# A change to a kernel

A Trainium2 kernel in Tile for eight cores. Each change is traced through the code before it is run; then its result is given, and at the end why.

## The inputs

From the reference program:

~~~python
kernel_name = 'mk_adaln_d2_jaxref_r8_8f2392'
~~~

The reference program's inputs, by name, type and shape, before any split over the cores:

~~~text
L0_attn_hidden_states: bfloat16 [1, 2048, 128]
L0_attn_Wq: bfloat16 [128, 128]
L0_attn_bq: bfloat16 [128]
L0_attn_Wk: bfloat16 [128, 128]
L0_attn_bk: bfloat16 [128]
L0_attn_Wv: bfloat16 [128, 128]
L0_attn_bv: bfloat16 [128]
L0_attn_Wo: bfloat16 [128, 128]
L0_attn_bo: bfloat16 [128]
L0_ffn_Wg: bfloat16 [128, 8]
L0_ffn_bg: bfloat16 [8]
L0_ffn_W1: bfloat16 [8, 128, 512]
L0_ffn_b1: bfloat16 [8, 512]
L0_ffn_W2: bfloat16 [8, 512, 128]
L0_ffn_b2: bfloat16 [8, 128]
L0_c: bfloat16 [1, 128]
L0_wmod: bfloat16 [128, 768]
L1_attn_slope_rate: bfloat16 [8, 1, 1]
L1_attn_qkvu_w: bfloat16 [512, 128]
L1_attn_qkvu_b: bfloat16 [512]
L1_attn_out_w: bfloat16 [128, 128]
L1_attn_out_b: bfloat16 [128]
L1_attn_theta: bfloat16 [8, 1, 16]
L1_ffn_router_W: bfloat16 [128, 15]
L1_ffn_router_b: bfloat16 [15]
L1_ffn_sW1: bfloat16 [128, 128]
L1_ffn_sb1: bfloat16 [128]
L1_ffn_sW2: bfloat16 [128, 128]
L1_ffn_sb2: bfloat16 [128]
L1_ffn_eW1: bfloat16 [15, 128, 128]
L1_ffn_eb1: bfloat16 [15, 128]
L1_ffn_eW2: bfloat16 [15, 128, 128]
L1_ffn_eb2: bfloat16 [15, 128]
L1_c: bfloat16 [1, 128]
L1_wmod: bfloat16 [128, 768]
~~~

## The kernel

This version passes the check below. Parts that the changes do not touch are left out, as marked.

~~~python
import numpy as np
import concourse.bass as bass
from concourse import mybir
f32 = mybir.dt.float32
bf = mybir.dt.bfloat16
A = mybir.AluOpType
AF = mybir.ActivationFunctionType
X = mybir.AxisListType.X
G8 = [list(range(8))]
T = 2048
def input_shard_spec():
    return {}
def _coef():
    i = np.arange(128)[:, None]
    a = np.arange(16)[None, :]
    co = np.zeros((8, 2, 128, 16))
    for r in range(1, 8):
        th = 2 * np.pi * ((r * (128 * a + i)) % T) / T
        co[r, 0] = np.cos(th)
        co[r, 1] = -np.sin(th)
    co[0, 0] = (a % 2 == 0) * np.ones((128, 1))
    co[0, 1] = (a % 2 == 1) * np.ones((128, 1))
    return co
# ... lines 24 to 28 left out
        for S in range(8):
# ... lines 30 to 86 left out
def _consts():
    p = np.arange(128)
    ident = np.eye(128)
    tril = (p[:, None] <= p[None, :]).astype(np.float64)
    nrow = np.tile(np.arange(256.0)[None, :], (128, 1))
# ... lines 92 to 102 left out
def kernel(tc, ins, outs):
    nc = tc.nc
    out = outs[0]
    I = ins
    tab_d = nc.inline_tensor(_tables(), name="tab_d")
    con_d = nc.inline_tensor(_consts(), name="con_d")
    V, S, P, PE = nc.vector, nc.scalar, nc.gpsimd, nc.tensor
    SYNC = mybir.DependencyInfo(mybir.DependencyClass.Sync, mybir.DependencyReason.DATA)
    def after(a, b):
        tc.add_manual_dep(a.ins, b.ins.name, SYNC, reason="order")
    with tc.sbuf_pool(name="sb", bufs=1) as sb, tc.psum_pool(name="pp", bufs=1) as pp, tc.manual_schedule():
        def t(shape, dt=f32, name=None):
            return sb.tile(shape, dt, name=name)
        def ps(dt=f32, tag="ps"):
            return pp.tile([128, 512 if dt == f32 else 1024], dt, tag=tag, name=tag, bufs={"ps": 5, "pr": 2, "dm": 1}[tag])
        def pr(dt=f32):
            return ps(dt, "pr")
        oneb = t([128, 512], bf, "oneb")
# ... lines 121 to 131 left out
        dm = ps(tag="dm")
        def warm(n, cols=512):
            for _ in range(n):
                PE.matmul(dm[:, 0:cols], lhsT=oneb[:, 0:128], rhs=oneb[:, 0:cols], start=True, stop=True)
        def load(name, ap, shape, eng=nc.sync, dt=bf):
            w = t(shape, dt, "w_" + name)
            eng.dma_start(out=w[:], in_=ap)
            return w
        def col(n):
            return I[n].rearrange("(c o) -> c o", o=1)
        def row(n):
            return I[n].rearrange("(o c) -> o c", o=1)
# ... lines 144 to 155 left out
        NT = 64 + 512 + 512 + 516 + 512 + 512
# ... lines 157 to 175 left out
        tF = tab[:, 2116:2628].rearrange("p (k b f) -> p k b f", k=2, b=2)
        ident = con[:, 0:128]
        bmask = con[:, 128:132]
        phc = con[:, 132:133]
        ddiag = con[:, 133:325]
        tril = con[:, 325:453]
        nrow = con[:, 453:709]
        perm = con[:, 709:1221].rearrange("p (a b f) -> p a b f", a=2, b=2)
        def loads_spectrum(ev_):
            ds = [nc.sync.dma_start(out=con[:, 133:709], in_=con_d[:, 133:709]),
                  nc.sync.dma_start(out=tab[:, 1604:2116], in_=tabp[:, 1604:2116]),
                  nc.sync.dma_start(out=tab[:, 2116:2628], in_=tabp[:, 2116:2628])]
            after(ds[0], ev_)
        Wg = t([128, 8], bf, "Wg")
        bg = t([1, 8], bf, "bg")
        b1 = t([8, 512], bf, "b1")
        b2 = t([8, 128], bf, "b2")
        W1 = t([128, 8, 512], bf, "W1")
        W2 = t([128, 4, 8, 128], bf, "W2")
        qw = t([128, 4, 128], bf, "qw")
        qb = t([1, 512], bf, "qb")
        def loads_ffn0(ev_):
            W1v = I["L0_ffn_W1"].rearrange("e c h -> c e h")
            W2v = I["L0_ffn_W2"].rearrange("e (k h) c -> h k e c", k=4)
            d = nc.sync.dma_start(out=Wg[:], in_=I["L0_ffn_Wg"][:, :])
            after(d, ev_)
            nc.sync.dma_start(out=bg[:], in_=row("L0_ffn_bg"))
            nc.sync.dma_start(out=b1[:], in_=I["L0_ffn_b1"][:, :])
            nc.sync.dma_start(out=b2[:], in_=I["L0_ffn_b2"][:, :])
            nc.sync.dma_start(out=W1[:, 0:4], in_=W1v[:, 0:4])
            nc.sync.dma_start(out=W1[:, 4:8], in_=W1v[:, 4:8])
            nc.sync.dma_start(out=qw[:], in_=I["L1_attn_qkvu_w"].rearrange("(g e) c -> e g c", g=4))
            nc.sync.dma_start(out=qb[:], in_=row("L1_attn_qkvu_b"))
            for k in range(2):
                nc.sync.dma_start(out=W2[:, k], in_=W2v[:, k])
        ow = t([128, 128], bf, "ow")
        ob = t([1, 128], bf, "ob")
        rW = t([128, 15], bf, "rW")
        rb = t([1, 15], bf, "rb")
        eW1 = t([128, 16, 128], bf, "eW1")
        eW2 = t([128, 16, 128], bf, "eW2")
        eb1 = t([16, 128], bf, "eb1")
        eb2 = t([16, 128], bf, "eb2")
        def loads_l1(ev_):
# ... lines 220 to 223 left out
            nc.sync.dma_start(out=ob[:], in_=row("L1_attn_out_b"))
            nc.sync.dma_start(out=rW[:], in_=I["L1_ffn_router_W"][:, :])
            nc.sync.dma_start(out=rb[:], in_=row("L1_ffn_router_b"))
            nc.sync.dma_start(out=eb2[0:15], in_=I["L1_ffn_eb2"][:, :])
            nc.sync.dma_start(out=eb2[15:16], in_=row("L1_ffn_sb2"))
# ... lines 229 to 234 left out
            nc.sync.dma_start(out=con[:, 709:1221], in_=con_d[:, 709:1221])
        def bnt(nm):
            return t([128, 2, 6], f32, nm + "st"), t([128, 2, 2], f32, nm + "mv")
        def bnst(xin, sm_, b):
            V.bn_stats(sm_[0][:, b, :], xin[:, b, :])
        def bnag(sm_):
            for b in range(2):
                V.bn_aggr(sm_[1][:, b, :], sm_[0][:, b, :])
            return sm_[1]
        def stats(xin, nm):
            sm_ = bnt(nm)
            for b in range(2):
                bnst(xin, sm_, b)
            return bnag(sm_)
        def rstd(rr, src, eps):
            S.activation(rr[:], src, AF.Ln, bias=eps[:])
            return S.activation(rr[:], rr[:], AF.Exp, scale=-0.5)
        def zcol(zout, xin, mv, rr, b):
            V.tensor_scalar(zout[:, b, :], in0=xin[:, b, :], scalar1=mv[:, b, 0:1],
                            scalar2=rr[:, b:b + 1], op0=A.subtract, op1=A.mult)
        def exchange(dst, src, pat, kind="rearrange"):
            with tc.collective(replica_groups=G8, shared_outs=[dst], sems=1) as cc:
                (r,) = cc.sems
                inc = cc.remote_dma_broadcast_einops(dst, src, remote_sem=r, **{kind: pat})
                cc.wait_inc(r, inc, acquire=[dst])
        def hilo(dst, src):
            V.tensor_copy(dst[:, :, 0], src)
            V.tensor_tensor(dst[:, :, 1], in0=src, in1=dst[:, :, 0], op=A.subtract)
        def mod_cols(hl, wm, nm):
            pm = pr()
            for j in range(6):
                PE.matmul(pm[:, 2 * j:2 * j + 2], lhsT=wm[:, 128 * j:128 * j + 128], rhs=hl[:, 0, :], start=True, stop=True)
            mc = t([128, 6], f32, nm + "mc")
            V.tensor_reduce(mc[:], pm[:, 0:12].rearrange("p (j k) -> p j k", k=2), axis=X, op=A.add)
            mcv = mc[:].rearrange("p (a b) -> p a b", b=3)[:, :, 1]
            V.tensor_scalar(mcv, in0=mcv, scalar1=1.0, scalar2=None, op0=A.add)
            return mc
        def gate_rows_pe(hl, wm, nm):
            prw = pr()
            for n_, j in enumerate((2, 5)):
                for k in range(2):
                    PE.matmul(prw[:, 128 * n_:128 * n_ + 128], lhsT=hl[:, 0, k:k + 1].to_broadcast([128, 128]),
                              rhs=wm[:, 128 * j:128 * j + 128], start=(k == 0), stop=(k == 1))
            g = t([128, 256], f32, nm + "g")
            S.copy(g[:], prw[:, 0:256])
            return g
        def gate_rows(g, nm):
            sg = t([128, 256], f32, nm + "sg")
            ng = t([128, 256], f32, nm + "ng")
            V.tensor_scalar(sg[:], in0=g[:], scalar1=0.0, scalar2=2.0, op0=A.is_ge, op1=A.mult)
            V.tensor_scalar(ng[:], in0=g[:], scalar1=-1.0, scalar2=0.25, op0=A.mult, op1=A.max)
            V.tensor_tensor(g[:], in0=g[:], in1=ng[:], op=A.max)
            V.scalar_tensor_tensor(g[:], in0=sg[:], scalar=-1.0, in1=g[:], op0=A.add, op1=A.mult)
# ... lines 288 to 295 left out
        identb = t([128, 128], bf, "identb")
# ... lines 297 to 304 left out
        for n_, w in enumerate((Wq, Wk, Wv)):
# ... lines 306 to 320 left out
        mc0 = mod_cols(hl0, wm0, "m0")
        pg = pr()
        PE.matmul(pg[:, 0:128], lhsT=wT[:, 1, :], rhs=wT[:, 0, :], start=True, stop=True)
        GT = t([128, 128], f32, "GT")
# ... lines 325 to 328 left out
        for n_, w in enumerate((Wq, Wk, Wv)):
            PE.matmul(pb[:, 2 * n_:2 * n_ + 2], lhsT=w[:], rhs=sah[:, 0, :], start=True, stop=True)
        warm(1)
        gr0 = gate_rows_pe(hl0, wm0, "m0")
# ... lines 333 to 335 left out
        for n_, bb_ in enumerate((bq, bk, bv)):
# ... lines 337 to 377 left out
        VD = t([128, 258], f32, "VD")
# ... lines 379 to 395 left out
        U = t([128, 2], f32, "U")
# ... lines 397 to 431 left out
        MAG = 12582912.0
# ... lines 433 to 440 left out
        def top24(dst, src, w):
            V.max(dst[:, 0:8], src)
            V.match_replace(w[:, 0, :], in_to_replace=dst[:, 0:8], in_values=src, imm_value=-3e38)
            V.max(dst[:, 8:16], w[:, 0, :])
            V.match_replace(w[:, 1, :], in_to_replace=dst[:, 8:16], in_values=w[:, 0, :], imm_value=-3e38)
            V.max(dst[:, 16:24], w[:, 1, :])
        v24 = t([8, 24], f32, "v24")
        top24(v24, pT[0:8, 0:256], t([8, 2, 256], f32, "w16"))
        vx = t([8, 8, 24], f32, "vx")
        V.tensor_tensor(vx[:], in0=v24[:].unsqueeze(1).to_broadcast([8, 8, 24]),
                        in1=ddiag[0:8, :].rearrange("p (a b) -> p a b", a=8), op=A.mult)
        pF = ps()
        PE.matmul(pF[:, 0:192], lhsT=onef[0:8, :], rhs=vx[:].rearrange("p a b -> p (a b)"), start=True, stop=True)
        warm(7)
        g24 = t([128, 24], f32, "g24")
        top24(g24, pF[:, 0:192], t([128, 2, 192], f32, "wg_"))
# ... lines 457 to 462 left out
        ywh = t([128, 2, 2], bf, "ywh")
        hilo(ywh, yw[:])
        pW = ps()
        for q in range(2):
            o = slice(128 * (1 - q), 128 * (1 - q) + 128)
            for k in range(2):
                PE.matmul(pW[:, 2 * q:2 * q + 2], lhsT=tBh[:, k, o], rhs=ywh[:, k, :], start=(k == 0), stop=False)
# ... lines 470 to 473 left out
        us = t([128, 256], f32, "us")
        warm(2)
        pi = [ps(), ps()]
        for q in range(2):
            h_ = slice(128 * q, 128 * q + 128)
            V.tensor_scalar(ag[:, h_], in0=yA[:, h_], scalar1=wc[:, 0:1], scalar2=None, op0=A.mult)
            V.scalar_tensor_tensor(ag[:, h_], in0=yB[:, h_], scalar=wc[:, 1:2], in1=ag[:, h_], op0=A.mult, op1=A.add)
            for m in range(2):
                PE.matmul(pi[m][:, 0:128], lhsT=tI[:, q, m, :], rhs=ag[:, h_], start=(q == 0), stop=(q == 1))
        for m in range(2):
            S.copy(us[:, 128 * m:128 * m + 128], pi[m][:, 0:128])
        def gate_w(W, brow, mc, n, nm):
            wgm = t([128, n], f32, nm + "wgm")
            V.tensor_scalar(wgm[:], in0=W[:], scalar1=mc[:, 4:5], scalar2=None, op0=A.mult)
            sbh = t([128, 1, 2], bf, nm + "sbh")
            hilo(sbh, mc[:, 3:4])
            pgb = pr()
            for k in range(2):
                PE.matmul(pgb[0:1, 0:n], lhsT=sbh[:, 0, k:k + 1], rhs=W[:], start=(k == 0), stop=(k == 1))
            br = t([1, n], f32, nm + "br")
            V.tensor_tensor(br[:], in0=pgb[0:1, 0:n], in1=brow[:], op=A.add)
            brh = t([1, n, 2], bf, nm + "brh")
            hilo(brh, br[:])
            return wgm, brh
        Wgm, bgr = gate_w(Wg, bg, mc0, 8, "g0")
        ur = t([128, 256], f32, "ur")
        exchange(ur[:], us[:], "R (S p) f -> S (R p) f")
        xsb = t([128, 2, 128], f32, "xsb")
        V.tensor_tensor(xsb[:], in0=pbo[:, 0:128].unsqueeze(1).to_broadcast([128, 2, 128]), in1=xs[:], op=A.add)
        mc1 = mod_cols(hl1, wm1, "m1")
        gr1 = gate_rows_pe(hl1, wm1, "m1")
        V.scalar_tensor_tensor(arg[:], in0=kk_[:], scalar=-C1, in1=arg[:], op0=A.mult, op1=A.add)
        warm(4)
        wg2 = [P.tensor_tensor(W2[:, k, 2 * e2:2 * e2 + 2, :], in0=W2[:, k, 2 * e2:2 * e2 + 2, :],
                               in1=gr0[:, 128:256].unsqueeze(1).to_broadcast([128, 2, 128]), op=A.mult)
               for k in range(2) for e2 in range(4)]
        P.tensor_tensor(b2[:], in0=b2[:], in1=gr0[0:8, 128:256], op=A.mult)
        x1 = t([128, 2, 128], f32, "x1")
        mv2 = bnt("l2")
        for b in range(2):
            po = ps()
            for k in range(2):
                pol = PE.matmul(po[:, 0:128], lhsT=tF[:, k, b, :], rhs=ur[:, 128 * k:128 * k + 128], start=(k == 0), stop=(k == 1))
            V.tensor_tensor(x1[:, b, :], in0=po[:, 0:128], in1=xsb[:, b, :], op=A.add)
            bnst(x1, mv2, b)
        loads_l1(pol)
        for k in range(2, 4):
            for e2 in range(4):
                P.tensor_tensor(W2[:, k, 2 * e2:2 * e2 + 2, :], in0=W2[:, k, 2 * e2:2 * e2 + 2, :],
                                in1=gr0[:, 128:256].unsqueeze(1).to_broadcast([128, 2, 128]), op=A.mult)
        S.preload_act_table_set("natural_log_exp_and_others")
        S.activation(thes[:, 2:4], thes[:, 2:4], AF.Exp)
        S.activation(thes[:, 8:16], thes[:, 8:16], AF.Exp)
        psc = pr()
        def gate_bias(psc, b, brh, n):
            for k in range(2):
                PE.matmul(psc[:, 16 * b:16 * b + n], lhsT=oneb[0:1, 0:128], rhs=brh[:, :, k], start=(k == 0), stop=False)
        def norm_T(xin, sm_, mc, js, jc, nm, fill, want_z=True):
            mv = bnag(sm_)
            rr = t([128, 2], f32, nm + "rr")
            rstd(rr, mv[:, :, 1], eps5)
            if not want_z:
                S.preload_act_table_set("silu_and_others")
            z = t([128, 2, 128], f32, nm + "z")
            hT = t([128, 256], bf, nm + "hT")
            zT = t([128, 256], f32, nm + "zT") if want_z else None
            pz = [ps(), ps()] if want_z else [ps()]
            for b in range(2):
                zcol(z, xin, mv, rr, b)
            fill()
            if not want_z:
                for b in range(2):
                    PE.transpose(pz[0][:, 128 * b:128 * b + 128], z[:, b, :], ident)
                V.tensor_scalar(hT[:], in0=pz[0][:, 0:256], scalar1=mc[:, jc:jc + 1], scalar2=mc[:, js:js + 1], op0=A.mult, op1=A.add)
                return zT, hT
            for b in range(2):
                PE.transpose(pz[b][:, 0:128], z[:, b, :], ident)
            warm(1)
            s0, s1 = slice(0, 128), slice(128, 256)
            S.copy(zT[:, s0], pz[0][:, 0:128])
            V.tensor_copy(zT[:, s1], pz[1][:, 0:128])
            V.tensor_scalar(hT[:], in0=zT[:], scalar1=mc[:, jc:jc + 1], scalar2=mc[:, js:js + 1], op0=A.mult, op1=A.add)
            return zT, hT
        def fill2():
            warm(5)
            gate_bias(psc, 0, bgr, 8)
        z2T, h2T = norm_T(x1, mv2, mc0, 3, 4, "l2", fill2)
        for b in range(2):
            if b == 1:
                gate_bias(psc, 1, bgr, 8)
            PE.matmul(psc[:, 16 * b:16 * b + 8], lhsT=z2T[:, 128 * b:128 * b + 128], rhs=Wgm[:], start=False, stop=True)
        pac = ps(tag="dm")
        for b in range(2):
            PE.matmul(pac[:, 128 * b:128 * b + 128], lhsT=ident, rhs=x1[:, b, :], start=(b == 0), stop=False, skip_group_check=True)
        m8 = t([128, 2, 8], f32, "m8")
        oh = t([128, 2, 8], bf, "oh")
        ohf = t([128, 2, 8], f32, "ohf")
        for b in range(2):
            V.max(m8[:, b, :], psc[:, 16 * b:16 * b + 8])
        V.tensor_tensor(oh[:], in0=psc[:, 0:32].rearrange("p (b f) -> p b f", b=2)[:, :, 0:8],
                        in1=m8[:, :, 0:1].to_broadcast([128, 2, 8]), op=A.is_ge)
        pmk = [pr(bf), pr(bf)]
        for q_ in range(2):
            for e in range(4):
                for b in range(2):
                    PE.transpose(pmk[q_][:, 256 * e + 128 * b:256 * e + 128 * b + 128],
                                 oh[:, b, 4 * q_ + e:4 * q_ + e + 1].to_broadcast([128, 128]), identb[:])
        mT = t([8, 256], bf, "mT")
        pmT = ps(bf)
        for b in range(2):
            PE.transpose(pmT[0:8, 128 * b:128 * b + 128], oh[:, b, :], identb[:])
        xm = t([128, 8, 256], bf, "xm")
        mk1 = t([128, 4, 128], bf, "mk1")
        for q_ in range(4):
            V.tensor_tensor(xm[:, 2 * q_:2 * q_ + 2, :], in0=h2T[:].unsqueeze(1).to_broadcast([128, 2, 256]),
                            in1=pmk[q_ // 2][:, 512 * (q_ % 2):512 * (q_ % 2) + 512].rearrange("p (a b) -> p a b", a=2), op=A.mult)
        S.copy(mT[:], pmT[0:8, 0:256])
        S.copy(mk1[:], pmk[1][:].rearrange("p (e b f) -> p e b f", e=4, b=2)[:, :, 1])
        ph = [ps() for _ in range(4)]
        def w1(k, e):
            if e == 8:
                PE.matmul(ph[k][:, 0:256], lhsT=b1[:, 128 * k:128 * k + 128], rhs=mT[:], start=False, stop=True)
            else:
                PE.matmul(ph[k][:, 0:256], lhsT=W1[:, e, 128 * k:128 * k + 128], rhs=xm[:, e, :], start=(e == 0), stop=False)
        for e in range(6):
            for k in range(4):
                w1(k, e)
        pq = pr(bf)
        for g in range(4):
            PE.transpose(pq[:, 128 * g:128 * g + 128], qw[:, g, :], identb[:])
        po_ = pr(bf)
        PE.transpose(po_[:, 0:128], ow[:], identb[:])
        PE.transpose(po_[:, 128:144], eb1[:], identb[0:16, 0:16])
        for k in range(4):
            for e in range(6, 9):
                w1(k, e)
        gate_rows(gr1, "m1")
        V.scalar_tensor_tensor(arg[:], in0=kk_[:], scalar=-C2, in1=arg[:], op0=A.mult, op1=A.add)
        V.tensor_scalar(arg[:], in0=arg[:], scalar1=phq[:, 1:2], scalar2=3.1415925, op0=A.add, op1=A.min)
        V.tensor_scalar(arg[:], in0=arg[:], scalar1=-3.1415925, scalar2=None, op0=A.max)
        es = thes[:, 2:4]
        em1 = t([128, 8], f32, "em1")
        V.tensor_scalar(em1[:], in0=thes[:, 8:16], scalar1=-1.0, scalar2=None, op0=A.add)
        wqk = t([128, 2, 2, 4, 2, 16], bf, "wqk")
        wkvu = t([128, 384], bf, "wkvu")
        qbd = t([1, 2, 2, 4, 2, 16], bf, "qbd")
        S.copy(wkvu[:], pq[:, 128:512])
        for d in range(2):
            V.tensor_copy(wqk[:, :, :, :, d, :].rearrange("p a g h d -> p (a g h) d"), pq[:, 0:256].rearrange("p (a d) -> p a d", d=16))
            V.tensor_copy(qbd[:, :, :, :, d, :].rearrange("p a g h d -> p (a g h) d"), qb[:, 0:256].rearrange("p (a d) -> p a d", d=16))
        hr = t([128, 4, 256], bf, "hr")
        S.activation(hr[:, 0, :], ph[0][:, 0:256], AF.Relu)
        V.tensor_scalar(hr[:, 1, :], in0=ph[1][:, 0:256], scalar1=0.0, scalar2=None, op0=A.max)
        S.activation(hr[:, 2, :], ph[2][:, 0:256], AF.Relu)
        V.tensor_scalar(hr[:, 3, :], in0=ph[3][:, 0:256], scalar1=0.0, scalar2=None, op0=A.max)
        S.preload_act_table_set("silu_and_others")
        S.activation(trig[:], arg[:], AF.Sin)
        S.preload_act_table_set("natural_log_exp_and_others")
        hm = t([128, 4, 4, 128], bf, "hm")
        for k in range(4):
            V.tensor_tensor(hm[:, k], in0=hr[:, k, 128:256].unsqueeze(1).to_broadcast([128, 4, 128]), in1=mk1[:], op=A.mult)
        ohf = t([128, 2, 8], f32, "ohf")
        V.tensor_copy(ohf[:], oh[:])
        msk = t([128, 4, 2, 128], bf, "msk")
        for g in range(2):
            for h in range(4):
                P.tensor_scalar(msk[:, h, g, :], in0=tril, scalar1=em1[:, 4 * g + h:4 * g + h + 1], scalar2=1.0, op0=A.mult, op1=A.add)
        P.tensor_tensor(eb2[:], in0=eb2[:], in1=gr1[0:16, 128:256], op=A.mult)
        for n2 in range(4):
            P.tensor_tensor(eW2[:, 4 * n2:4 * n2 + 4], in0=eW2[:, 4 * n2:4 * n2 + 4],
                            in1=gr1[:, 128:256].unsqueeze(1).to_broadcast([128, 4, 128]), op=A.mult)
        x2 = t([128, 2, 128], f32, "x2")
        yms = t([128, 2, 8, 128], bf, "yms")
        for b in range(2):
            PE.matmul(pac[:, 128 * b:128 * b + 128], lhsT=mT[:, 128 * b:128 * b + 128], rhs=b2[:], start=False, stop=False, skip_group_check=True)
        def w2(py_, b, eh, k, first, last):
            PE.matmul(py_[:], lhsT=hr[:, k, 128 * b:128 * b + 128],
                      rhs=W2[:, k, 4 * eh:4 * eh + 4, :].rearrange("p a b -> p (a b)"), start=first, stop=last)
        def mask_y(py_, b, e0, n):
            V.tensor_tensor(yms[:, b, e0:e0 + n, :], in0=py_.rearrange("p (a b) -> p a b", b=128),
                            in1=ohf[:, b, e0:e0 + n].unsqueeze(2).to_broadcast([128, n, 128]), op=A.mult)
        def add_y(b, es_, last):
            for e in es_:
                PE.matmul(pac[:, 128 * b:128 * b + 128], lhsT=identb[:], rhs=yms[:, b, e, :], start=False,
                          stop=(last and e == 7), skip_group_check=True)
        pyo = [ps(), ps(), ps()]
        for n_, (b, eh) in enumerate(((0, 0), (0, 1), (1, 0))):
            for k in range(4):
                w2(pyo[n_], b, eh, k, k == 0, k == 3)
        ptr = pr(bf)
        for b in range(2):
            for g in range(2):
                PE.transpose(ptr[:, 256 * b + 128 * g:256 * b + 128 * g + 128], trig[:, g, 128 * b:128 * b + 128], identb[:])
        mask_y(pyo[0][:], 0, 0, 4)
        mask_y(pyo[1][:], 0, 4, 4)
        mask_y(pyo[2][:], 1, 0, 4)
        owT = t([128, 128], bf, "owT")
        eb1T = t([128, 16], f32, "eb1T")
        obr = t([1, 128], bf, "obr")
        V.tensor_tensor(owT[:], in0=po_[:, 0:128], in1=gr1[:, 0:128], op=A.mult)
        V.tensor_copy(eb1T[:], po_[:, 128:144])
        V.tensor_tensor(obr[:], in0=ob[:], in1=gr1[0:1, 0:128], op=A.mult)
        trigT = t([128, 2, 8, 2, 16], bf, "trigT")
        V.tensor_copy(trigT[:].rearrange("p b h c d -> p (b h c d)"), ptr[:, 0:512])
        Wrm, brr = gate_w(rW, rb, mc1, 15, "g1")
        coefS = t([128, 8, 2], f32, "coefS")
        for g in range(2):
            V.scalar_tensor_tensor(coefS[:, :, g], in0=tsm[:, 40:48], scalar=es[:, g:g + 1], in1=tsm[:, 48:56], op0=A.mult, op1=A.add)
        for k in range(3):
            for e in range(4):
                PE.matmul(pac[:, 128:256], lhsT=hm[:, k, e, :], rhs=W2[:, k, 4 + e, :], start=False, stop=False, skip_group_check=True)
        add_y(0, range(8), True)
        add_y(1, range(4), False)
        for e in range(4):
            PE.matmul(pac[:, 128:256], lhsT=hm[:, 3, e, :], rhs=W2[:, 3, 4 + e, :], start=False, stop=(e == 3), skip_group_check=True)
        S.copy(x2[:].rearrange("p a b -> p (a b)"), pac[:, 0:256])
        xc = t([128, 2, 128], f32, "xc")
        exchange(xc[:].rearrange("p a b -> p (a b)"), x2[:].rearrange("p a b -> p (a b)"), "R (S p) f -> S (R p) f")
        pqk = [ps(), ps()]
        pk = pr()
        pvu = pr()
        dm = ps(tag="dm")
        def fill3():
            warm(4)
            for b in range(2):
                PE.matmul(pk[:, 128 * b:128 * b + 128], lhsT=oneb[0:1, 0:128], rhs=qb[:, 128:256], start=(b == 0), stop=False, skip_group_check=True)
            for b in range(2):
                PE.matmul(pvu[:, 256 * b:256 * b + 256], lhsT=oneb[0:1, 0:128], rhs=qb[:, 256:512], start=(b == 0), stop=False, skip_group_check=True)
            for n_, a_ in enumerate((1, 0)):
                for g in range(2):
                    PE.matmul(pqk[n_][:, 256 * g:256 * g + 256], lhsT=qbd[:, a_, g].rearrange("p h d e -> p (h d e)"), rhs=oneb[0:1, 0:256],
                              start=(g == 0), stop=False, skip_group_check=True)
            warm(3)
        mv3 = bnt("l3")
        for b in range(2):
            bnst(xc, mv3, b)
        _, h3T = norm_T(xc, mv3, mc1, 0, 1, "l3", fill3, want_z=False)
        for b in range(2):
            PE.matmul(pk[:, 128 * b:128 * b + 128], lhsT=h3T[:, 128 * b:128 * b + 128], rhs=wkvu[:, 0:128], start=False, stop=True, skip_group_check=True)
        for b in range(2):
            PE.matmul(pvu[:, 256 * b:256 * b + 256], lhsT=h3T[:, 128 * b:128 * b + 128], rhs=wkvu[:, 128:384], start=False, stop=True, skip_group_check=True)
        for n_, a_ in enumerate((1, 0)):
            for g in range(2):
                o = pqk[n_][:, 256 * g:256 * g + 256]
                PE.matmul(o, lhsT=wqk[:, a_, g].rearrange("p h d e -> p (h d e)"), rhs=h3T[:], start=False, stop=True, skip_group_check=True)
        vb = t([128, 2, 128], bf, "vb")
        skt = t([128, 2, 128], bf, "skt")
# ... lines 721 to 727 left out
        for n_ in range(2):
# ... lines 729 to 733 left out
        def state(o, b, g, h, first, last):
            PE.matmul(o, lhsT=kt[:, b, g, 32 * h:32 * h + 32], rhs=vb[:, b, 64 * g + 16 * h:64 * g + 16 * h + 16], start=first, stop=last, skip_group_check=True)
# ... lines 736 to 748 left out
        for n_ in range(2):
# ... lines 750 to 754 left out
        for h in range(4):
            pe_ = ps()
            for g in range(2):
                for b in range(2):
# ... lines 759 to 761 left out
            if h % 2:
                S.copy(er[:, h // 2, :], pe_[:])
        def emul(h):
            src = pes[h][:] if h % 2 == 0 else er[:, h // 2, :]
            V.tensor_tensor(em[:, h], in0=src.rearrange("p (g b n) -> p g b n", g=2, b=2),
                            in1=msk[:, h].unsqueeze(2).to_broadcast([128, 2, 2, 128]), op=A.mult)
        emul(0)
        V.tensor_copy(own[:, 0, :], pst[:, 32:64])
        V.tensor_tensor(own[:, 1, :].rearrange("p (g f) -> p g f", g=2), in0=pst[:, 0:32].rearrange("p (g f) -> p g f", g=2),
                        in1=es.unsqueeze(2).to_broadcast([128, 2, 16]), op=A.mult)
        for h in range(1, 4):
            emul(h)
        for b in range(2):
            S.copy(ub[:, b, :], pvu[:, 256 * b + 128:256 * b + 256])
        sc = t([128, 8, 32], f32, "sc")
        P.tensor_tensor(sc[:].rearrange("p r (g f) -> p (r g) f", g=2), in0=sall[:].rearrange("p r (g f) -> p (r g) f", g=2),
                        in1=coefS[:].rearrange("p r g -> p (r g)").unsqueeze(2).to_broadcast([128, 16, 16]), op=A.mult)
        for n_ in (4, 2, 1):
            P.tensor_tensor(sc[:, 0:n_], in0=sc[:, 0:n_], in1=sc[:, n_:2 * n_], op=A.add)
        sfin = t([128, 2, 32], bf, "sfin")
        P.tensor_tensor(sfin[:], in0=sc[:, 0:1].to_broadcast([128, 2, 32]), in1=own[:], op=A.add)
        sbd = t([128, 4, 4, 16], bf, "sbd")
        V.tensor_tensor(sbd[:], in0=sfin[:].rearrange("p b (g f) -> p (b g) f", g=2).unsqueeze(2).to_broadcast([128, 4, 4, 16]),
                        in1=bmask.unsqueeze(1).unsqueeze(3).to_broadcast([128, 4, 4, 16]), op=A.mult)
        x3 = t([128, 2, 128], f32, "x3")
        yb = t([128, 2, 128], bf, "yb")
        ms = t([128, 2], f32, "ms")
        sq = t([128, 2, 128], f32, "sq")
        yT = t([128, 256], bf, "yT")
        pob = pr()
        PE.matmul(pob[:, 0:128], lhsT=oneb[0:1, 0:128], rhs=obr[:], start=True, stop=True)
        xcb = t([128, 2, 128], f32, "xcb")
        for b in range(2):
            S.activation(xcb[:, b, :], pob[:, 0:128], AF.Copy)
        P.tensor_tensor(xcb[:], in0=xcb[:], in1=xc[:], op=A.add)
        pout = [ps(), ps()]
        warm(2)
        for b in range(2):
            for g in range(2):
                for h in range(4):
                    PE.matmul(pout[b][:, 64 * g + 16 * h:64 * g + 16 * h + 16], lhsT=em[:, h, g, b, :],
                              rhs=vb[:, b, 64 * g + 16 * h:64 * g + 16 * h + 16], start=(g == 0 and h == 0), stop=False, skip_group_check=True)
        for b in range(2):
            for g in range(2):
                PE.matmul(pout[b][:, 64 * g:64 * g + 64], lhsT=qk[:, 1, g, 128 * b:128 * b + 128],
                          rhs=sbd[:, 2 * b + g].rearrange("p h d -> p (h d)"), start=False, stop=(g == 1), skip_group_check=True)
            V.tensor_tensor(yb[:, b, :], in0=pout[b][:, 0:128], in1=ub[:, b, :], op=A.mult)
            S.activation(sq[:, b, :], pout[b][:, 0:128], AF.Square, scale=float(128 ** -0.5), accum_out=ms[:, b:b + 1])
        rstd(ms, ms[:], eps6)
        warm(1)
        px3 = [ps(), ps()]
        for b in range(2):
            pyT = pr(bf)
            PE.transpose(pyT[:, 0:128], yb[:, b, :], identb[:])
            V.tensor_copy(yT[:, 128 * b:128 * b + 128], pyT[:, 0:128])
            warm(1)
        for b in range(2):
            PE.matmul(px3[b][:, 0:128], lhsT=yT[:, 128 * b:128 * b + 128], rhs=owT[:], start=True, stop=True)
        mv4 = bnt("l4")
        for b in range(2):
            V.scalar_tensor_tensor(x3[:, b, :], in0=px3[b][:, 0:128], scalar=ms[:, b:b + 1], in1=xcb[:, b, :], op0=A.mult, op1=A.add)
            bnst(x3, mv4, b)
        pl = ps()
        def fill4():
            warm(5)
            gate_bias(pl, 0, brr, 15)
        z4T, h4T = norm_T(x3, mv4, mc1, 3, 4, "l4", fill4)
        for b in range(2):
            if b == 1:
                gate_bias(pl, 1, brr, 15)
            PE.matmul(pl[:, 16 * b:16 * b + 15], lhsT=z4T[:, 128 * b:128 * b + 128], rhs=Wrm[:], start=False, stop=True)
        n8 = t([128, 2, 8], f32, "n8")
        nm_ = t([128, 2], f32, "nm_")
        ex = t([128, 2, 16], f32, "ex")
        sm = t([128, 2], f32, "sm")
        lgv = pl[:, 0:32].rearrange("p (b f) -> p b f", b=2)
        for b in range(2):
            V.max(n8[:, b, :], lgv[:, b, 0:15])
        V.tensor_scalar(nm_[:], in0=n8[:, :, 0], scalar1=-1.0, scalar2=None, op0=A.mult)
        for b in range(2):
            S.activation(ex[:, b, 0:15], lgv[:, b, 0:15], AF.Exp, bias=nm_[:, b:b + 1], accum_out=sm[:, b:b + 1])
        V.reciprocal(sm[:], sm[:])
        for b in range(2):
            V.scalar_tensor_tensor(ex[:, b, 0:15], in0=lgv[:, b, 0:15], scalar=n8[:, b, 2:3], in1=ex[:, b, 0:15], op0=A.is_ge, op1=A.mult)
        V.tensor_tensor(cw[:, :, 0:15], in0=ex[:, :, 0:15], in1=sm[:].unsqueeze(2).to_broadcast([128, 2, 15]), op=A.mult)
        hs = t([128, 16, 256], bf, "hs")
        hh = t([128, 16, 256], bf, "hh")
        cT = t([16, 256], bf, "cT")
        order = [15, 14] + list(range(14))
        phh = {}
        pcb = {}
        def up(n2):
            p_ = ps()
            phh[n2] = p_
            for n_, e in enumerate(order[2 * n2:2 * n2 + 2]):
                PE.matmul(p_[:, 256 * n_:256 * n_ + 256], lhsT=eW1[:, e, :], rhs=h4T[:], start=True, stop=True)
            for n_, e in enumerate(order[2 * n2:2 * n2 + 2]):
                d = hs if e == 15 else hh
                if n2 >= 2 and n2 % 2 == 0 and n_ == 1:
                    V.tensor_scalar(d[:, e, :], in0=p_[:, 256 * n_:256 * n_ + 256], scalar1=eb1T[:, e:e + 1], scalar2=0.0, op0=A.add, op1=A.max)
                else:
                    S.activation(d[:, e, :], p_[:, 256 * n_:256 * n_ + 256], AF.Relu, bias=eb1T[:, e:e + 1])
        def bc(n2):
            es_ = order[2 * n2:2 * n2 + 2]
            pc = pr(bf)
            for n_, e in enumerate(es_):
                if e == 15:
                    continue
                for b in range(2):
                    PE.transpose(pc[:, 256 * n_ + 128 * b:256 * n_ + 128 * b + 128], cw[:, b, e:e + 1].to_broadcast([128, 128]), identb[:])
            if n2 == 0:
                V.tensor_tensor(hs[:, 14, :], in0=hh[:, 14, :], in1=pc[:, 256:512], op=A.mult)
            else:
                V.tensor_tensor(hs[:, es_[0]:es_[0] + 2, :], in0=hh[:, es_[0]:es_[0] + 2, :], in1=pc[:, 0:512].rearrange("p (a b) -> p a b", a=2), op=A.mult)
        def pairs(ap):
            return ap.rearrange("p (t b) -> p b t", b=2)
        def down(n2):
            for n_, e in enumerate(order[2 * n2:2 * n2 + 2]):
                for b in range(2):
                    acc_(b, pairs(hs[:, e, :])[:, b, :], eW2[:, e, :], stop=(n2 == 7 and n_ == 1))
        up(0)
        pa1 = ps(tag="dm")
        pa2 = ps()
        pacc = [pa1[:, 0:128], pa2[:, 0:128]]
        def acc_(b, lhsT, rhs, start=False, stop=False):
            PE.matmul(pacc[b], lhsT=lhsT, rhs=rhs, start=start, stop=stop, skip_group_check=True)
# ... lines 888 to 891 left out
        up(2)
        pcT = pr(bf)
        for b in range(2):
            PE.transpose(pcT[0:16, 128 * b:128 * b + 128], cw[:, b, :], identb[:])
        V.tensor_copy(cT[:], pcT[0:16, 0:256])
        bc(0)
        for b in range(2):
            acc_(b, pairs(cT[:])[:, b, :], eb2[:])
        for n2 in range(8):
            if n2 + 1 < 8:
                bc(n2 + 1)
            if n2 + 3 < 8:
                up(n2 + 3)
            down(n2)
        x4 = t([128, 2, 128], bf, "x4")
        S.copy(x4[:, 0, :], pacc[0])
        V.tensor_copy(x4[:, 1, :], pacc[1])
        every = t([128, 8, 2, 128], bf, "every")
        with tc.collective(replica_groups=G8, shared_outs=[every[0:64], every[64:128]], sems=2) as cc:
            for h in range(2):
                hp = slice(64 * h, 64 * h + 64)
                cc.remote_dma_broadcast_einops(every[hp].rearrange("p r a b -> p r (a b)"), x4[hp].rearrange("p a b -> p (a b)"),
                                               remote_sem=cc.sems[h], repeat="R p f -> S p R f")
            for h in range(2):
                cc.wait_inc(cc.sems[h], 16, acquire=[every[64 * h:64 * h + 64]])
        ov = out[0].rearrange("(r p b) c -> p r (b c)", r=8, b=2)
        for h in range(2):
            hp = slice(64 * h, 64 * h + 64)
            nc.sync.dma_start(out=ov[hp], in_=every[hp].rearrange("p r a b -> p r (a b)"))
~~~

## The check

Each version is built for the chip and then run in the instruction-level simulator with its race detector on. The run must end, and the outputs must be finite and agree with the reference within bounds. A version can fail by a data race, a semaphore race, a deadlock, NaN or inf, wrong values, a read of memory that it has not written, or a refusal by the build. The simulator fills memory that was never written with NaN and refuses most reads of bytes that still belong to an earlier tile. Tile gives a tile its slot at its first write; tiles of one tag take their slots in the order in which the code first writes them, while other ready work may be reordered; a deadlock over slots is found when the kernel is built.

## Change 1, to the kernel above

~~~diff
--- before.py
+++ after.py
@@ -188,8 +188,11 @@
             after(ds[0], ev_)
         Wg = t([128, 8], bf, "Wg")
         bg = t([1, 8], bf, "bg")
-        b1 = t([8, 512], bf, "b1")
-        b2 = t([8, 128], bf, "b2")
+        b1 = t([128, 512], bf, "b1")
+        b2 = t([128, 128], bf, "b2")
+        mT = t([128, 256], bf, "mT")
+        for z_ in (b1, b2, mT):
+            P.memset(z_[:], 0.0)
         W1 = t([128, 8, 512], bf, "W1")
         W2 = t([128, 4, 8, 128], bf, "W2")
         qw = t([128, 4, 128], bf, "qw")
@@ -200,8 +203,8 @@
             d = nc.sync.dma_start(out=Wg[:], in_=I["L0_ffn_Wg"][:, :])
             after(d, ev_)
             nc.sync.dma_start(out=bg[:], in_=row("L0_ffn_bg"))
-            nc.sync.dma_start(out=b1[:], in_=I["L0_ffn_b1"][:, :])
-            nc.sync.dma_start(out=b2[:], in_=I["L0_ffn_b2"][:, :])
+            nc.sync.dma_start(out=b1[0:8], in_=I["L0_ffn_b1"][:, :])
+            nc.sync.dma_start(out=b2[0:8], in_=I["L0_ffn_b2"][:, :])
             nc.sync.dma_start(out=W1[:, 0:4], in_=W1v[:, 0:4])
             nc.sync.dma_start(out=W1[:, 4:8], in_=W1v[:, 4:8])
             nc.sync.dma_start(out=qw[:], in_=I["L1_attn_qkvu_w"].rearrange("(g e) c -> e g c", g=4))
@@ -482,7 +485,7 @@
                 PE.matmul(pi[m][:, 0:128], lhsT=tI[:, q, m, :], rhs=ag[:, h_], start=(q == 0), stop=(q == 1))
         for m in range(2):
             S.copy(us[:, 128 * m:128 * m + 128], pi[m][:, 0:128])
-        def gate_w(W, brow, mc, n, nm):
+        def gate_w(W, mc, n, nm):
             wgm = t([128, n], f32, nm + "wgm")
             V.tensor_scalar(wgm[:], in0=W[:], scalar1=mc[:, 4:5], scalar2=None, op0=A.mult)
             sbh = t([128, 1, 2], bf, nm + "sbh")
@@ -490,12 +493,15 @@
             pgb = pr()
             for k in range(2):
                 PE.matmul(pgb[0:1, 0:n], lhsT=sbh[:, 0, k:k + 1], rhs=W[:], start=(k == 0), stop=(k == 1))
+            return wgm, pgb
+        def gate_b(pgb, brow, n, nm):
             br = t([1, n], f32, nm + "br")
             V.tensor_tensor(br[:], in0=pgb[0:1, 0:n], in1=brow[:], op=A.add)
             brh = t([1, n, 2], bf, nm + "brh")
             hilo(brh, br[:])
-            return wgm, brh
-        Wgm, bgr = gate_w(Wg, bg, mc0, 8, "g0")
+            return brh
+        Wgm, pgb0 = gate_w(Wg, mc0, 8, "g0")
+        bgr = gate_b(pgb0, bg, 8, "g0")
         ur = t([128, 256], f32, "ur")
         exchange(ur[:], us[:], "R (S p) f -> S (R p) f")
         xsb = t([128, 2, 128], f32, "xsb")
@@ -507,7 +513,7 @@
         wg2 = [P.tensor_tensor(W2[:, k, 2 * e2:2 * e2 + 2, :], in0=W2[:, k, 2 * e2:2 * e2 + 2, :],
                                in1=gr0[:, 128:256].unsqueeze(1).to_broadcast([128, 2, 128]), op=A.mult)
                for k in range(2) for e2 in range(4)]
-        P.tensor_tensor(b2[:], in0=b2[:], in1=gr0[0:8, 128:256], op=A.mult)
+        P.tensor_tensor(b2[0:8], in0=b2[0:8], in1=gr0[0:8, 128:256], op=A.mult)
         x1 = t([128, 2, 128], f32, "x1")
         mv2 = bnt("l2")
         for b in range(2):
@@ -534,16 +540,16 @@
             rstd(rr, mv[:, :, 1], eps5)
             if not want_z:
                 S.preload_act_table_set("silu_and_others")
-            z = t([128, 2, 128], f32, nm + "z")
+            z = t([128, 2, 128], f32 if want_z else bf, nm + "z")
             hT = t([128, 256], bf, nm + "hT")
             zT = t([128, 256], f32, nm + "zT") if want_z else None
-            pz = [ps(), ps()] if want_z else [ps()]
+            pz = [ps(), ps()] if want_z else [ps(bf)]
             for b in range(2):
                 zcol(z, xin, mv, rr, b)
             fill()
             if not want_z:
                 for b in range(2):
-                    PE.transpose(pz[0][:, 128 * b:128 * b + 128], z[:, b, :], ident)
+                    PE.transpose(pz[0][:, 128 * b:128 * b + 128], z[:, b, :], identb[:])
                 V.tensor_scalar(hT[:], in0=pz[0][:, 0:256], scalar1=mc[:, jc:jc + 1], scalar2=mc[:, js:js + 1], op0=A.mult, op1=A.add)
                 return zT, hT
             for b in range(2):
@@ -552,7 +558,7 @@
             s0, s1 = slice(0, 128), slice(128, 256)
             S.copy(zT[:, s0], pz[0][:, 0:128])
             V.tensor_copy(zT[:, s1], pz[1][:, 0:128])
-            V.tensor_scalar(hT[:], in0=zT[:], scalar1=mc[:, jc:jc + 1], scalar2=mc[:, js:js + 1], op0=A.mult, op1=A.add)
+            S.activation(hT[:], zT[:], AF.Identity, scale=mc[:, jc:jc + 1], bias=mc[:, js:js + 1])
             return zT, hT
         def fill2():
             warm(5)
@@ -572,23 +578,25 @@
             V.max(m8[:, b, :], psc[:, 16 * b:16 * b + 8])
         V.tensor_tensor(oh[:], in0=psc[:, 0:32].rearrange("p (b f) -> p b f", b=2)[:, :, 0:8],
                         in1=m8[:, :, 0:1].to_broadcast([128, 2, 8]), op=A.is_ge)
-        pmk = [pr(bf), pr(bf)]
-        for q_ in range(2):
-            for e in range(4):
-                for b in range(2):
-                    PE.transpose(pmk[q_][:, 256 * e + 128 * b:256 * e + 128 * b + 128],
-                                 oh[:, b, 4 * q_ + e:4 * q_ + e + 1].to_broadcast([128, 128]), identb[:])
-        mT = t([8, 256], bf, "mT")
-        pmT = ps(bf)
-        for b in range(2):
-            PE.transpose(pmT[0:8, 128 * b:128 * b + 128], oh[:, b, :], identb[:])
+        pmk = [ps(bf), pr(bf), pr(bf)]
+        for e in range(8):
+            q_, o_ = (0, 0) if e < 2 else (1, 512) if e < 4 else (2, 1024)
+            for b in range(2):
+                PE.transpose(pmk[q_][:, 256 * e + 128 * b - o_:256 * e + 128 * b + 128 - o_],
+                             oh[:, b, e:e + 1].to_broadcast([128, 128]), identb[:])
         xm = t([128, 8, 256], bf, "xm")
         mk1 = t([128, 4, 128], bf, "mk1")
+        pmT = ps(bf)
         for q_ in range(4):
+            o_ = 512 if q_ == 3 else 0
             V.tensor_tensor(xm[:, 2 * q_:2 * q_ + 2, :], in0=h2T[:].unsqueeze(1).to_broadcast([128, 2, 256]),
-                            in1=pmk[q_ // 2][:, 512 * (q_ % 2):512 * (q_ % 2) + 512].rearrange("p (a b) -> p a b", a=2), op=A.mult)
-        S.copy(mT[:], pmT[0:8, 0:256])
-        S.copy(mk1[:], pmk[1][:].rearrange("p (e b f) -> p e b f", e=4, b=2)[:, :, 1])
+                            in1=pmk[min(q_, 2)][:, o_:o_ + 512].rearrange("p (a b) -> p a b", a=2), op=A.mult)
+        Wrm = t([128, 15], f32, "Wrm")
+        V.tensor_scalar(Wrm[:], in0=rW[:], scalar1=mc1[:, 4:5], scalar2=None, op0=A.mult)
+        sbh1 = t([128, 1, 2], bf, "sbh1")
+        hilo(sbh1, mc1[:, 3:4])
+        S.copy(mT[0:8], pmT[0:8, 0:256])
+        S.copy(mk1[:], pmk[2][:].rearrange("p (e b f) -> p e b f", e=4, b=2)[:, :, 1])
         ph = [ps() for _ in range(4)]
         def w1(k, e):
             if e == 8:
@@ -598,12 +606,23 @@
         for e in range(6):
             for k in range(4):
                 w1(k, e)
+            if e == 1:
+                for b in range(2):
+                    PE.transpose(pmT[0:8, 128 * b:128 * b + 128], oh[:, b, :], identb[:])
+        wqk = t([128, 2, 2, 4, 2, 16], bf, "wqk")
+        wkvu = t([128, 384], bf, "wkvu")
         pq = pr(bf)
         for g in range(4):
             PE.transpose(pq[:, 128 * g:128 * g + 128], qw[:, g, :], identb[:])
+        S.copy(wkvu[:], pq[:, 128:512])
+        for d in range(2):
+            S.copy(wqk[:, :, :, :, d, :].rearrange("p a g h d -> p (a g h) d"), pq[:, 0:256].rearrange("p (a d) -> p a d", d=16))
         po_ = pr(bf)
         PE.transpose(po_[:, 0:128], ow[:], identb[:])
         PE.transpose(po_[:, 128:144], eb1[:], identb[0:16, 0:16])
+        pgb1 = pr()
+        for k in range(2):
+            PE.matmul(pgb1[0:1, 0:15], lhsT=sbh1[:, 0, k:k + 1], rhs=rW[:], start=(k == 0), stop=(k == 1))
         for k in range(4):
             for e in range(6, 9):
                 w1(k, e)
@@ -614,12 +633,9 @@
         es = thes[:, 2:4]
         em1 = t([128, 8], f32, "em1")
         V.tensor_scalar(em1[:], in0=thes[:, 8:16], scalar1=-1.0, scalar2=None, op0=A.add)
-        wqk = t([128, 2, 2, 4, 2, 16], bf, "wqk")
-        wkvu = t([128, 384], bf, "wkvu")
+        brr = gate_b(pgb1, rb, 15, "g1")
         qbd = t([1, 2, 2, 4, 2, 16], bf, "qbd")
-        S.copy(wkvu[:], pq[:, 128:512])
         for d in range(2):
-            V.tensor_copy(wqk[:, :, :, :, d, :].rearrange("p a g h d -> p (a g h) d"), pq[:, 0:256].rearrange("p (a d) -> p a d", d=16))
             V.tensor_copy(qbd[:, :, :, :, d, :].rearrange("p a g h d -> p (a g h) d"), qb[:, 0:256].rearrange("p (a d) -> p a d", d=16))
         hr = t([128, 4, 256], bf, "hr")
         S.activation(hr[:, 0, :], ph[0][:, 0:256], AF.Relu)
@@ -675,7 +691,6 @@
         V.tensor_tensor(obr[:], in0=ob[:], in1=gr1[0:1, 0:128], op=A.mult)
         trigT = t([128, 2, 8, 2, 16], bf, "trigT")
         V.tensor_copy(trigT[:].rearrange("p b h c d -> p (b h c d)"), ptr[:, 0:512])
-        Wrm, brr = gate_w(rW, rb, mc1, 15, "g1")
         coefS = t([128, 8, 2], f32, "coefS")
         for g in range(2):
             V.scalar_tensor_tensor(coefS[:, :, g], in0=tsm[:, 40:48], scalar=es[:, g:g + 1], in1=tsm[:, 48:56], op0=A.mult, op1=A.add)
@@ -795,12 +810,14 @@
             S.activation(xcb[:, b, :], pob[:, 0:128], AF.Copy)
         P.tensor_tensor(xcb[:], in0=xcb[:], in1=xc[:], op=A.add)
         pout = [ps(), ps()]
-        warm(2)
+        warm(3)
         for b in range(2):
             for g in range(2):
                 for h in range(4):
                     PE.matmul(pout[b][:, 64 * g + 16 * h:64 * g + 16 * h + 16], lhsT=em[:, h, g, b, :],
                               rhs=vb[:, b, 64 * g + 16 * h:64 * g + 16 * h + 16], start=(g == 0 and h == 0), stop=False, skip_group_check=True)
+                    if b == 0 and g == 0:
+                        warm((1, 2, 1, 0)[h])
         for b in range(2):
             for g in range(2):
                 PE.matmul(pout[b][:, 64 * g:64 * g + 64], lhsT=qk[:, 1, g, 128 * b:128 * b + 128],
@@ -823,13 +840,14 @@
             bnst(x3, mv4, b)
         pl = ps()
         def fill4():
-            warm(5)
+            warm(7)
             gate_bias(pl, 0, brr, 15)
         z4T, h4T = norm_T(x3, mv4, mc1, 3, 4, "l4", fill4)
         for b in range(2):
             if b == 1:
                 gate_bias(pl, 1, brr, 15)
             PE.matmul(pl[:, 16 * b:16 * b + 15], lhsT=z4T[:, 128 * b:128 * b + 128], rhs=Wrm[:], start=False, stop=True)
+        warm(1)
         n8 = t([128, 2, 8], f32, "n8")
         nm_ = t([128, 2], f32, "nm_")
         ex = t([128, 2, 16], f32, "ex")
@@ -857,7 +875,7 @@
                 PE.matmul(p_[:, 256 * n_:256 * n_ + 256], lhsT=eW1[:, e, :], rhs=h4T[:], start=True, stop=True)
             for n_, e in enumerate(order[2 * n2:2 * n2 + 2]):
                 d = hs if e == 15 else hh
-                if n2 >= 2 and n2 % 2 == 0 and n_ == 1:
+                if n2 in (3, 4, 5, 6) and n_ == 1:
                     V.tensor_scalar(d[:, e, :], in0=p_[:, 256 * n_:256 * n_ + 256], scalar1=eb1T[:, e:e + 1], scalar2=0.0, op0=A.add, op1=A.max)
                 else:
                     S.activation(d[:, e, :], p_[:, 256 * n_:256 * n_ + 256], AF.Relu, bias=eb1T[:, e:e + 1])
@@ -907,14 +925,13 @@
         S.copy(x4[:, 0, :], pacc[0])
         V.tensor_copy(x4[:, 1, :], pacc[1])
         every = t([128, 8, 2, 128], bf, "every")
-        with tc.collective(replica_groups=G8, shared_outs=[every[0:64], every[64:128]], sems=2) as cc:
-            for h in range(2):
-                hp = slice(64 * h, 64 * h + 64)
+        qs = [slice(32 * h, 32 * h + 32) for h in range(4)]
+        with tc.collective(replica_groups=G8, shared_outs=[every[hp] for hp in qs], sems=4) as cc:
+            for h, hp in enumerate(qs):
                 cc.remote_dma_broadcast_einops(every[hp].rearrange("p r a b -> p r (a b)"), x4[hp].rearrange("p a b -> p (a b)"),
                                                remote_sem=cc.sems[h], repeat="R p f -> S p R f")
-            for h in range(2):
-                cc.wait_inc(cc.sems[h], 16, acquire=[every[64 * h:64 * h + 64]])
+            for h, hp in enumerate(qs):
+                cc.wait_inc(cc.sems[h], 16, acquire=[every[hp]])
         ov = out[0].rearrange("(r p b) c -> p r (b c)", r=8, b=2)
-        for h in range(2):
-            hp = slice(64 * h, 64 * h + 64)
+        for h, hp in enumerate(qs):
             nc.sync.dma_start(out=ov[hp], in_=every[hp].rearrange("p r a b -> p r (a b)"))
~~~

### Trace

1. The diff in order.
 - b1, b2 and mT become 128-row tiles, zeroed by `P.memset`; the loads go to rows 0 to 8.
 - gate_w is split into gate_w (returns wgm, pgb) and gate_b.
 - The b2 gating is cut to `b2[0:8]`.
 - norm_T: z is bf16 when want_z is false, with a `ps(bf)` destination and identb; hT for want_z moves to `S.activation(... AF.Identity ...)`.
 - pmk becomes one ps and two pr tiles. pmT's tile() call, its transposes and its copy change places. Wrm and sbh1 move up.
 - The pmT transposes go inside the `for e in range(6)` loop. The wqk/wkvu copies move to ScalarE, earlier. pgb1 is a new pr tile.
 - brr comes from gate_b. Some warm counts change. The engine choice in up() changes.
 - The last collective goes from two pieces of 64 partitions and two semaphores to four of 32 and four.

2. b1, b2, mT. Are the added rows defined when TensorE reads all 128? `for z_ in (b1, b2, mT): P.memset(z_[:], 0.0)` writes each whole tile before the loads in code order, and the loads overwrite rows 0 to 8. The overlap gives tracked write-after-write dependencies. `w1(k, 8)` then contracts 128 rows, of which 120 are zero on both sides. GpSimd writes SBUF only, which is legal. Bytes per partition hardly change, since fewer rows already reserved them on all 128.

3. gate_w/gate_b for layer 0. `Wgm, pgb0 = gate_w(Wg, mc0, 8, "g0")` is followed directly by `bgr = gate_b(pgb0, bg, 8, "g0")`. The instructions and their order are the old ones. Closed.

4. norm_T. With want_z false, the transposed input, the identity and the output are all bf16. Each output run is 128 elements of 2 bytes at offset 0 or 256 bytes, so every pair is an aligned word, the form for which the Trainium skill (PSUM page) says that each element lands at its own address. VectorE reads bf16 PSUM legally. With want_z true, hT is scale·zT + bias on ScalarE with per-partition operands, the same formula. Both close.

5. pmk indices. For e=0, 1: q_=0, o_=0, columns 0 to 511. For e=2, 3: q_=1, o_=512, columns 0 to 511. For e=4 to 7: q_=2, o_=1024, columns 0 to 1023. The reads are `pmk[min(q_, 2)][:, o_:o_ + 512]`: q_=0 → pmk[0]; 1 → pmk[1]; 2 → pmk[2] at 0; 3 → pmk[2] at 512. These match. mk1 reads pmk[2] as e=4, b=2, which is experts 4 to 7. Closed.

6. pr slots (two). psc is released after the `oh` instruction, and the pmk transposes all depend on oh, so pmk[1] and pmk[2] can get slots. pq then waits for xm q_=1, po_ for xm q_=2, 3 and the mk1 copy, and pgb1 for pq's readers, `S.copy(wkvu...)` and the two wqk copies, now written before pgb1. pgb1 is freed by gate_b's `br`, which precedes ptr. No cycle appears here.

7. pmT. The order of the lines in the new code is:
 - `pmT = ps(bf)`, which allocates nothing yet;
 - the four xm products;
 - the Wrm and sbh1 instructions;
 - `S.copy(mT[0:8], pmT[0:8, 0:256])`;
 - `S.copy(mk1[:], ...)`;
 - `ph = [ps() for _ in range(4)]`;
 - the loop over e, where only `if e == 1:` holds `PE.transpose(pmT[0:8, 128 * b:128 * b + 128], oh[:, b, :], identb[:])`.

 Does any write of pmT come before the copy? Formerly both transposes stood immediately after the tile() call, above the copy. The diff deletes those lines, and the only remaining writers of pmT are in the e==1 trip, after the w1 calls of e=0 and e=1, eight matmuls later. The copy is therefore the first access of pmT.

8. Could dependency tracking save it? Dependencies follow the order in which code accesses a tile. A read with no earlier write gets no read-after-write edge; the later transposes would get a write-after-read edge behind the copy. So the copy takes 8 rows × 256 bf16 columns that nothing has put into this tile. The slot also belongs to the first write: at the copy pmT has no slot, and the bank it would later take is an earlier tile's. The ps sequence is pmk[0], ph0, ph1, ph2, ph3, which fills five, and pmT is sixth, to reuse pmk[0]'s bank after xm q_=0. The copy's data are then either unwritten or another tile's bytes.

9. Is there a second copy into mT after the transposes? `w1(k, 8)` reads `mT[:]` as the one-hot mask, and pac's bias matmul reads `mT[:, 128 * b:...]` with b2. Between the e==1 trip and those lines there is no other write of mT, and the memset rows are only zeros. So nothing repairs the early copy; the one-hot data in pmT are never read.

10. Could it show as a slot deadlock instead? If the copy held for the transposes, they need only pmk[0] free, which needs only xm q_=0 on VectorE. That has no link to the ScalarE copy, so a cycle is not evident. The read itself is the fault.

11. Layer 1 gate. rW's load is in loads_l1, called at `loads_l1(pol)`, earlier than the moved `Wrm` read. mc1 is made before. `brr` and `Wrm` are named before norm_T "l4" and the matmuls after it use them. Closed.

12. warm and dm. The added warms come after `dm = ps(tag="dm")` following the x2 copy, and before pa1's first write. The pout warms write dm's bank, not pout's, so they clear no bits of the open groups. Closed.

13. up(). n2 in 3, 4, 5, 6 with n_=1 picks VectorE; same formula and same bank. Closed.

14. Last exchange. Four slices of 32 cover 128 rows, each with its own semaphore and acquire. The count 16 per semaphore was also used for 64-row pieces; a DMA's completion count is a fixed 16-style increment and not a byte count in the Trainium skill (DMA page), though what the broadcast helper adds per sender is not printed. Left possible, but late in the program.

15. Weighing. The pmT copy before its only writers is certain on every schedule and comes early. NaN reaching an output would be its consequence if the read were let through; a builder complaint about an unplaced tile is a smaller possibility. The forecast is a read of a tile that has not been written.

Verdict before the run: it reads memory that it has not written, or goes out of bounds (chance of passing: 3 in 100).

### Result

The version read memory that it had not written, or went out of bounds.

~~~text
concourse.bass_interp.WorkerFailure: Worker process crashed during simulation: 1 (exit code 1), 2 (exit code 1), 3 (exit code 1), 4 (exit code 1), 5 (exit code 1), 6 (exit code 1), 7 (exit code 1), 8 (exit code 1)
Worker 1 raised RuntimeError: Attempt to read data for psum tensor ps_617 (id: 34) accessed memory that's potentially conflicting with
- ps_456 (line 117, id: 21)
(The other workers' errors are in this exception's `raised`, and on stderr.)
~~~

## Trying a fix

Step 7 found it. `ps_617` is likely pmT, read by `S.copy(mT[0:8], ...)` before its only writers in the e == 1 trip; `ps_456` (id 21, line 117) is an earlier tile holding those bytes. The copy must follow both transposes and precede `w1(k, 8)`.

~~~diff
--- before.py
+++ after.py
@@ -596,5 +596,4 @@
         sbh1 = t([128, 1, 2], bf, "sbh1")
         hilo(sbh1, mc1[:, 3:4])
-        S.copy(mT[0:8], pmT[0:8, 0:256])
         S.copy(mk1[:], pmk[2][:].rearrange("p (e b f) -> p e b f", e=4, b=2)[:, :, 1])
         ph = [ps() for _ in range(4)]
@@ -610,4 +609,5 @@
                 for b in range(2):
                     PE.transpose(pmT[0:8, 128 * b:128 * b + 128], oh[:, b, :], identb[:])
+                S.copy(mT[0:8], pmT[0:8, 0:256])
         wqk = t([128, 2, 2, 4, 2, 16], bf, "wqk")
         wkvu = t([128, 384], bf, "wkvu")
~~~

The copy now depends on both transposes, and `w1(k, 8)` and the b2 matmuls depend on the copy. As the sixth ps tile after pmk[0] and four ph tiles, pmT needs only the xm product of q_ = 0 to free a bank, which waits for none of ph, so no slot cycle is seen. Remaining risks are the later pr order, the bf16 z and the four-piece exchange, which the first fault hid; their counts and shapes appear sound. Chance of passing: 87 in 100.

The patched version passed the check.

The run confirms that both transposes must come before the mT copy, and it met no second fault; it was not run on a chip. The patch cures the fault: the copy now depends on the data that it reads, and `w1(k, 8)` on the copy. It keeps the later transposes and the rest of change 1. The patch moves only this read of pmT and the error is gone, which bears out that `ps_617` is pmT.

## Why change 1 failed

The check states the rule: a tile gets its slot at its first write, and most reads of bytes that still belong to an earlier tile are refused. Dependencies follow code order, so a read placed above every writer has no producer to wait for. Before the change both transposes stood above the copy and gave it that producer.

A chip would also be given wrong values (not run): the copy would put stale bank contents into mT, which then selects the b1 and b2 biases wrongly, and no later line rewrites mT.

The trace in hindsight. The forecast was right, by the true cause. Step 7 decided it by listing the lines in order; steps 8 and 9 followed the read to its bank and its use.

Step 1 is false in "its copy change places": the copy keeps its place before the mk1 copy, and only the tile() call and the transposes moved. It is also false that the wkvu copy moves to ScalarE: `S.copy(wkvu[:], pq[:, 128:512])` was on ScalarE before and only stands earlier, while the two wqk copies do change engine. Nor is pgb1 a new pr tile: `gate_w(rW, rb, mc1, 15, "g1")` took one for the same matmuls before, after ptr, and change 1 moves it ahead of ptr. Where steps 1 and 2 say rows 0 to 8, the slice `0:8` holds rows 0 to 7.

Step 14 describes the count of a local DMA, which is not where this 16 comes from: in a `repeat=` broadcast each of the eight senders adds 2 to every receiver's semaphore, which makes 16 for slices of 64 rows and of 32 alike.

The result settles step 10's doubt, since the program was built and ran. The patched version keeps the four-slice exchange and the pr tiles of step 6, so step 6's finding of no cycle stands and the doubt of step 14 closes in the simulator.

To carry over. When a tile's writers are moved later in a Tile kernel, find every reader of that tile and check that each still follows, in code order, the writes of the bytes that it reads, because a read placed before such a write does not wait for it.
